# A change to a kernel

A Trainium2 kernel in raw Bass. Each change is traced through the code before it is run; then its result is given, and at the end why.

## The inputs

From the reference program:

~~~python
kernel_name = 'mk_xattn_ffn_d1_seqx_r8_71bc03'
~~~

The reference program's inputs, by name, type and shape:

~~~text
x: float32 [16, 128, 128]
ctx_1024: float32 [16, 128, 128]
L0_xattn_Wq: float32 [8, 64]
L0_xattn_bq: float32 [64]
L0_xattn_Wk: float32 [8, 64]
L0_xattn_bk: float32 [64]
L0_xattn_Wv: float32 [8, 64]
L0_xattn_bv: float32 [64]
L0_xattn_Wo: float32 [1024, 128]
L0_xattn_bo: float32 [128]
L0_ffn_router_w: float32 [128, 8]
L0_ffn_wv: float32 [8, 128, 512]
L0_ffn_sv: float32 [8, 1, 512]
L0_ffn_w: float32 [8, 128, 512]
L0_ffn_s: float32 [8, 1, 512]
L0_ffn_w1: float32 [8, 512, 128]
L0_ffn_s1: float32 [8, 1, 128]
~~~

## The kernel

This version passes the check below. Parts that the changes do not touch are left out, as marked.

~~~python
from contextlib import ExitStack
import concourse.bass as bass
from concourse import mybir
ALU = mybir.AluOpType
ACT = mybir.ActivationFunctionType
AX_X = mybir.AxisListType.X
F32 = mybir.dt.float32
I32 = mybir.dt.int32
U32 = mybir.dt.uint32
P = 128
NT = 16
G = 4
NG = NT // G
H = 16
HD = 8
DK = 64
E = 8
F = 512
FC = F // P
TOP = 2
ROWW = P + 2
TOKENS = NT * P
REGION = TOKENS + P
TILES = (TOP * TOKENS + E * (P - 1)) // P
SPARE = TOP * G
assert SPARE >= TILES - TOP * TOKENS // P
EARLY_G = NG // 2
EARLY = -(-(TOP * TOKENS * EARLY_G // NG - E * (P - 1)) // P)
LEFT = TILES - EARLY
assert REGION % P == 0
ROWS = E * REGION + SPARE * P
NOWHERE = 1 << 20
XB = 12
EPS = 1e-5
SCALE = DK ** -0.5
def xattn_moe_kernel(nc, x, ctx, Wq, bq, Wk, bk, Wv, bv, Wo, bo, router_w, wv, sv, w, s, w1, s1, out):
    stack = ExitStack()
    with stack:
        def sb(name, shape, dt=F32):
            return stack.enter_context(nc.sbuf_tensor(name, shape, dt))
        def sem(name):
            return stack.enter_context(nc.semaphore(name))
        bank = [stack.enter_context(nc.psum_tensor(f"bank{i}", [P, 512], F32)) for i in range(8)]
        halves = {"at": 256}
        def in_bank7(*shape):
            many = 1
            for n in shape:
                many *= n
            at = slice(halves["at"], halves["at"] + many)
            halves["at"] += many
            assert halves["at"] <= 512
            if len(shape) == 1:
                return bank[7][:, at]
            return bank[7][:, at].rearrange("p (a b) -> p a b", a=shape[0])
        expert_col, best = in_bank7(G, E), in_bank7(G)
        r_sum, r_inv, place = in_bank7(G), in_bank7(G), in_bank7(TOP, G)
        routed = nc.dram_tensor("routed", [ROWS, ROWW], F32, kind="Internal").ap()
        expert_out = nc.dram_tensor("expert_out", [TOP * TOKENS, P], F32, kind="Internal").ap()
        ident = sb("ident", [P, P])
        ones = sb("ones", [P, P])
        before = sb("before", [P, P])
# ... lines 62 to 83 left out
        out_biasT = sb("out_biasT", [P, HD])
        q_proj = sb("q_proj", [P, HD + 1, H])
        wq_sum = sb("wq_sum", [DK, 1])
        o_proj = sb("o_proj", [P, P])
        router = sb("router", [P, E])
        x_sb = sb("x_sb", [P, NT, P])
        ctx_sb = sb("ctx_sb", [P, NT, P])
        ctx_ig = sb("ctx_ig", [P, NT, HD, H])
        stats = sb("stats", [P, NT, 6])
        mv = sb("mv", [P, NT, 2])
        rstd = sb("rstd", [P, NT])
        shift = sb("shift", [P, NT])
        vtmp = sb("vtmp", [P, NT])
        xn = sb("xn", [P, 2, P])
        xnT = sb("xnT", [P, G, P])
        qk = sb("qk", [P, 2, HD, H * H])
        neg_max = sb("neg_max", [P, 2, H])
        scoresT = sb("scoresT", [P, 2, P])
        shifted = sb("shifted", [P, 2, H, H])
        probs = sb("probs", [P, 2, H, H])
        rowsum = sb("rowsum", [P, 2, H])
        rowinv = sb("rowinv", [P, 2, H])
        pv = sb("pv", [P, 2, H, H, HD])
        zT = sb("zT", [P, 2, P])
        mv2 = sb("mv2", [P, NT, 2])
        vtmp2 = sb("vtmp2", [P, G])
        centre2 = sb("centre2", [P, G])
        root_p = sb("root_p", [P, G])
        sum2 = sb("sum2", [P, NT])
        squares = sb("squares", [P, 2, P])
        rstd2 = sb("rstd2", [P, G])
# ... lines 115 to 160 left out
        got = [pv[:, g // 2, (g % 2) * HD:(g % 2 + 1) * HD, :, :].rearrange("p g h i -> p (g h i)")
               for g in range(NG)]
        fin = qk[:, :, :, :].rearrange("p a (q i) s -> p (a q) (i s)", q=2)
        ld_small, ld_wo, ld_bo, ld_router, ld_sv = (sem(n) for n in (
            "ld_small", "ld_wo", "ld_bo", "ld_router", "ld_sv"))
        ld_x = [sem(f"ld_x{g}") for g in range(NG)]
        ld_ctx = [sem(f"ld_ctx{g}") for g in range(NG)]
        ld_wv, ld_wg, ld_gs, ld_w1, ld_s1 = (sem(n) for n in ("ld_wv", "ld_wg", "ld_gs", "ld_w1", "ld_s1"))
        pool_set = sem("pool_set")
        setup_pe, setup_dve, setup_step = sem("setup_pe"), sem("setup_dve"), sem("setup_step")
        ln1_mv, ln1_rstd, ln1_shift = sem("ln1_mv"), sem("ln1_rstd"), sem("ln1_shift")
        ln1_eps, ln1_centre = sem("ln1_eps"), sem("ln1_centre")
        ln1_stats = sem("ln1_stats")
        ctx_turned = sem("ctx_turned")
        xn_ready, xnT_psum, xnT_ready = sem("xn_ready"), sem("xnT_psum"), sem("xnT_ready")
        q_psum, qk_ready = sem("q_psum"), sem("qk_ready")
        sT_psum, sT_ready = sem("sT_psum"), sem("sT_ready")
        s_psum, max_ready, s_shifted = sem("s_psum"), sem("max_ready"), sem("s_shifted")
        p_ready, sum_ready, inv_ready, p_normed = (sem(n) for n in ("p_ready", "sum_ready", "inv_ready", "p_normed"))
        pv_pool, pv_dve = sem("pv_pool"), sem("pv_dve")
        zT_psum, zT_ready, o_psum, x2_ready = (sem(n) for n in ("zT_psum", "zT_ready", "o_psum", "x2_ready"))
        sv_ready, bias_psum = sem("sv_ready"), sem("bias_psum")
        w1_scaled = sem("w1_scaled")
        mean2_ready = sem("mean2_ready")
        mv2_ready, eps2_ready, rstd2_ready, centre2_ready, shift2_ready = (
            sem(n) for n in ("mv2_ready", "eps2_ready", "rstd2_ready", "centre2_ready", "shift2_ready"))
        xn2_ready, carry_ready, meta_ready = sem("xn2_ready"), sem("carry_ready"), sem("meta_ready")
        rows_ready, xn2T_psum, xn2T_ready, logits_psum = (
            sem(n) for n in ("rows_ready", "xn2T_psum", "xn2T_ready", "logits_psum"))
        logits_shifted, logits_exp, picked_ready, gates_ready, rank_psum, pos_ready = (
            sem(n) for n in ("logits_shifted", "logits_exp", "picked_ready", "gates_ready", "rank_psum", "pos_ready"))
        route_step = sem("route_step")
        scattered = [[sem(f"scattered{g}_{b}") for b in range(2)] for g in range(NG)]
        counts_psum, counts_read, table_step, early_ready, table_ready, spared = (
            sem(n) for n in ("counts_psum", "counts_read", "table_step", "early_ready", "table_ready", "spared"))
        ends_ready, pool_table, left_ready = sem("ends_ready"), sem("pool_table"), sem("left_ready")
        prefilled = [sem(f"prefilled{g}") for g in range(NG)]
        xs_loaded = [sem(f"xs_loaded{b}") for b in range(XB)]
        y_sent = [sem(f"y_sent{b}") for b in range(XB)]
        xsT_psum, xsT_ready, gate_psum, val_psum = (
            sem(n) for n in ("xsT_psum", "xsT_ready", "gate_psum", "val_psum"))
        g_tile_ready, v_tile_ready = sem("g_tile_ready"), sem("v_tile_ready")
        act_ready, hid_ready, y_psum, yo_ready = (sem(n) for n in ("act_ready", "hid_ready", "y_psum", "yo_ready"))
        CHUNKS = [(0, 4), (4, 4), (8, 4), (12, 3), (15, 1)]
        got_rows = [sem(f"got_rows{n}") for n in range(len(CHUNKS))]
        pair_sum, fin_ready, stored = sem("pair_sum"), sem("fin_ready"), sem("stored")
        POOL_SET, EPS_SET = 17, 8
        SHARES = {3: 4, 6: 8, 7: 6, 10: 8, 11: 6}
        assert sum(SHARES.values()) == E * FC
        AHEAD = 2
        POOL_KEYS = 11
        NORM, LOGITS, PLACES = 6, 7, 8
        EARLY_TABLE = EARLY_G * G + 3
        POOL_TILES = NT - 2
        def sends(n):
            return {9: 2, 10: 3, 11: 5, 12: G * TOP} if n < EARLY_G - 1 else {9: 2, 11: G * TOP}
        def tile_at(g, j, lag):
            t = g * G + (AHEAD + j - lag)
            if isinstance(t, int) and not 0 <= t < NT:
                return None
            return t, (AHEAD + j - lag) % 2
        def quarter_of(j, lag):
            return (AHEAD + j - lag) % G
        def q_bank(b):
            return bank[1 + 4 * b]
        def group_at(g, j, lag):
            if (AHEAD + j - lag) % G:
                return None
            n = g + (AHEAD + j - lag) // G
            return None if isinstance(n, int) and not 0 <= n < NG else (n,)
        def picked_at(n):
            return picked_of[n % 2][:, :, 1:].rearrange("p e t -> p t e")
        def carry_at(n):
            return picked_of[n % 2][:, :, 0]
        def set_of(n):
            return (0, 1, 0, 2)[n]
        def second_on(t):
            return not isinstance(t, int) or t >= 2
        def first_on(t):
            return not isinstance(t, int) or t >= 1
        STEADY = range(-G, NT - AHEAD)
        def got_of(t0, many):
            return got[t0 // G][:, t0 % G * TOP * P:(t0 % G + many) * TOP * P].rearrange("p (t n) -> p t n", t=many)
        def values(eng, t, b, g0, g1):
            many = g1 - g0
            keys = ctx_sb[:, t, :].rearrange("p (g i) -> p g i", g=H)
            return eng.tensor_tensor(pv[:, b, g0:g1, :, :],
                                     probs[:, b, :, g0:g1].rearrange("p h g -> p g h").unsqueeze(3).to_broadcast([P, many, H, HD]),
                                     keys[:, g0:g1, :].unsqueeze(2).to_broadcast([P, many, H, HD]), ALU.mult)
        def landed(eng, n):
            for half in scattered[n]:
                eng.wait_ge(half, 16 * G * TOP // 2)
        full = (TILES - 3) // XB
        assert TILES - 3 == full * XB
        def ffn_steps(eng, ffn, first):
            for k in range(first, XB):
                ffn(0, k)
            with eng.Fori(1, full) as i:
                for k in range(XB):
                    ffn(i, k)
            for k in range(2):
                ffn(full, k)
        def y_bank(t, c):
            return bank[5] if isinstance(t, int) and t == 1 else bank[5 + c % 2]
        def ffn_tile(i, k, ahead, stages):
            if ahead not in stages:
                return None
            c = 1 + k + ahead
            if isinstance(i, int) and not 0 <= i * XB + c < TILES:
                return None
            return i * XB + c, c, i
        def uses(i, c):
            return i + (c // XB + 1)
        def experts_of(eng, table, at, many):
            table(eng.tensor_tensor_scan(tile_end[:, :], ones[:, 0:E], n_tiles[:, :], 0.0, ALU.mult, ALU.add))
            table(eng.tensor_tensor(passed[:, 0:many, :], tile_no[:, 0:many, :],
                                    tile_end[:, :].unsqueeze(1).to_broadcast([P, many, E]), ALU.is_ge))
            table(eng.tensor_reduce(tile_e[:, at], passed[:, 0:many, :], AX_X, ALU.add))
            table(eng.tensor_scalar(w_off[:, at], tile_e[:, at], float(E - 1), float(F), ALU.min, ALU.mult))
            table(eng.tensor_scalar(s_off[:, at], tile_e[:, at], float(E - 1), float(P), ALU.min, ALU.mult))
        def jumps_of(eng, table, at, many):
            table(eng.tensor_tensor(jumps[:, 0:many, :], passed[:, 0:many, :],
                                    jump[:, :].unsqueeze(1).to_broadcast([P, many, E]), ALU.mult))
            table(eng.tensor_reduce(tile_row[:, at], jumps[:, 0:many, :], AX_X, ALU.add))
        twice = lambda w: w.unsqueeze(1).to_broadcast([w.shape[0], 2, DK])
        SMALL = ((q9[0:HD, :], Wq), (k9[0:HD, :], Wk), (q9[HD:HD + 1, :], bq.unsqueeze(0)),
                 (v9[0:HD, :].rearrange("p (a v) -> p a v", a=2), twice(Wv)), (k9[HD:HD + 1, :], bk.unsqueeze(0)),
                 (v9[HD:HD + 1, :].rearrange("p (a v) -> p a v", a=2), twice(bv.unsqueeze(0))))
        with nc.Block() as block:
            @block.sync
            def _(sp):
# ... lines 292 to 310 left out
                def load(i, c):
                    if not (isinstance(i, int) and i == 0):
                        sp.wait_ge(y_sent[c], 16 * i)
                    r0 = sp.value_load(row_off[0:1, bass.ds(i * XB + c, 1)], min_val=0, max_val=ROWS - P)
                    sp.dma_start(xs[:, c, :], routed[bass.ds(r0, P), :]).then_inc(xs_loaded[c], 16)
                blocks = routed[0:E * REGION, :].rearrange("(e q) w -> e q w", e=E)
                for n in range(NG):
                    rows = blocks[:, n * G * P:(n + 1) * G * P, :].rearrange("e (p r) w -> p e (r w)", p=P)
                    sp.dma_start(rows, pad_rows[:, :, :].rearrange("p r w -> p (r w)").unsqueeze(1).to_broadcast([P, E, G * ROWW])).then_inc(
                        prefilled[n], 16)
                sp.wait_ge(early_ready, 1)
# ... lines 322 to 350 left out
            def _(pool):
                last_row, last_dest = pool.to_reg(ROWS - 1), pool.to_reg(TOP * TOKENS - 1)
                steps = [0]
                def built(ins):
                    steps[0] += 1
                    ins.then_inc(pool_set, 1)
                    pool.wait_ge(pool_set, steps[0])
# ... lines 358 to 384 left out
                def spare_tile(n):
                    r0 = E * REGION + n * P
                    pool.dma_start(routed[r0:r0 + P, :], pad_rows[:, 0, :]).then_inc(spared, 16)
# ... lines 388 to 400 left out
                def second_rstd(n, first=0, end=G, done=None):
                    done = n + 1 if done is None else done
                    at, of = slice(n * G + first, n * G + end), slice(first, end)
                    pool.wait_ge(mv2_ready, n * G + end)
                    pool.tensor_tensor(vtmp2[:, of], mv2[:, at, 1], eps[:, of], ALU.add).then_inc(eps2_ready, 1)
                    pool.wait_ge(eps2_ready, done)
                    pool.tensor_tensor(rstd2[:, of], vtmp2[:, of], minus_half[:, of], ALU.pow).then_inc(rstd2_ready, 1)
                    pool.tensor_tensor(centre2[:, of], mv2[:, at, 0], root_p[:, of], ALU.mult).then_inc(centre2_ready, 1)
                    pool.wait_ge(rstd2_ready, done)
                    pool.wait_ge(centre2_ready, done)
                    pool.tensor_tensor(shift2[:, of], centre2[:, of], rstd2[:, of], ALU.mult).then_inc(shift2_ready, 1)
                def step(g, j):
                    if a := group_at(g, j, NORM):
                        second_rstd(a[0])
                    a = tile_at(g, j, 1)
                    if a and a[0] < POOL_TILES:
                        t, b = a
                        if t % G == 0:
                            pool.wait_ge(ld_ctx[t // G], 16)
                        pool.wait_ge(p_normed, t + 1)
                        if second_on(t):
                            pool.wait_ge(zT_psum, t - 1)
                        values(pool, t, b, 0, POOL_KEYS).then_inc(pv_pool, 1)
                    for lag in range(PLACES + 1, PLACES + 1 + G):
                        if a := group_at(g, j, lag):
                            to_send = sends(a[0])
                            if lag in to_send:
                                scatters(a[0], max([0] + [to_send[m] for m in to_send if m < lag]), to_send[lag])
# ... lines 429 to 445 left out
                def table(ins):
                    done[0] += 1
                    ins.then_inc(pool_table, 1)
                    pool.wait_ge(pool_table, done[0])
# ... lines 450 to 466 left out
                def left_table():
                    table(pool.tensor_scalar(early_end[:, 1:], tile_end[:, :], float(EARLY), None, ALU.min))
                    table(pool.tensor_tensor(early[:, 0:E], early_end[:, 1:], early_end[:, 0:E], ALU.subtract))
                    table(pool.tensor_scalar(jump_left[:, :], early[:, 1:], float(P), float(REGION), ALU.mult, ALU.add))
                    pool.tensor_scalar(left_no[:, :], tile_no[:, 0:LEFT, 0], early[:, 0:1], None,
                                       ALU.add).then_inc(left_ready, 1)
# ... lines 473 to 481 left out
                for t in range(TILES):
# ... lines 483 to 485 left out
                    pool.indirect_dma_start(
                        out=expert_out[:, :],
                        out_offset=bass.IndirectOffsetOnAxis(ap=xs_i[:, t % XB, P:P + 1], axis=0),
                        in_=yo[:, t % XB, :], in_offset=None,
                        bounds_check=last_dest, oob_is_err=False).then_inc(y_sent[t % XB], 16)
            @block.scalar
            def _(act):
# ... lines 493 to 498 left out
                act.dma_start(wo_sb[:, :, :], Wo.rearrange("(c p) n -> p c n", p=P)).then_inc(ld_wo, 16)
                act.dma_start(out_bias[HD:HD + 1, :], bo.unsqueeze(0)).then_inc(ld_bo, 16)
                act.dma_start(sv_rows[:, :], sv.rearrange("e a (c p) -> (e a c) p", p=P)).then_inc(ld_sv, 16)
                act.dma_start(router[:, :], router_w).then_inc(ld_router, 16)
                def turn(g):
                    at = slice(g * G, g * G + G)
                    act.wait_ge(ld_ctx[g], 16)
                    nc.scalar.copy(ctx_ig[:, at, :, :],
                                   ctx_sb[:, at, :].rearrange("p t (h i) -> p t i h", h=H)).then_inc(ctx_turned, 1)
                def load_gelu():
                    nc.scalar.activation(pause_act[:, :], eps[:, 0:1], ACT.Gelu_apprx_tanh)
                def step(g, j):
                    if a := tile_at(g, j, 1):
                        exponentials(a[0])
                    if a := tile_at(g, j, 3):
                        residual(a[0])
                        second_mean(a[0])
                        second_squares(a[0])
                    if a := group_at(g, j, LOGITS):
                        normed(a[0], G // 2)
                    if a := tile_at(g, j, 0):
                        t, b = a
                        act.wait_ge(sT_psum, t + 1)
                        if first_on(t):
                            act.wait_ge(s_psum, t)
                        nc.scalar.copy(scoresT[:, :, :].rearrange("p c t -> p (c t)"),
                                       bank[2][:, 0:2 * P]).then_inc(sT_ready, 1)
                    for n, turns in enumerate(((-1, 0), (-1, 3), (0, 0), (0, 1))):
                        if (g, j) == turns:
                            turn(n)
                    if a := group_at(g, j, LOGITS):
                        turned(a[0])
                    if a := group_at(g, j, PLACES):
                        logits_exponentials(a[0])
                        rows_but_gates(a[0])
                    if a := tile_at(g, j, -2):
                        t, b = a
                        act.wait_ge(xnT_psum, t + 1)
                        if t >= G:
                            act.wait_ge(s_psum, t - (G - 1))
                        nc.scalar.copy(xnT[:, quarter_of(j, -2), :], bank[0][:, 0:P]).then_inc(xnT_ready, 1)
                    if g * G + j in SHARES:
                        value_scales(g * G + j)
                    if a := group_at(g, j, NORM):
                        normed(a[0], 0, G // 2)
                    if a := tile_at(g, j, 2):
                        z_turned(a[0])
                    if a := tile_at(g, j, -3):
                        first_normed(a[0])
                    if a := group_at(g, j, PLACES):
                        gates_in(a[0])
                def value_scales(now):
                    if now == min(SHARES):
                        act.wait_ge(ld_w1, 16)
                        act.wait_ge(sv_ready, 1)
                    first = sum(SHARES[n] for n in SHARES if n < now)
                    for c in range(first, first + SHARES[now]):
                        chunk = w1_sb[:, c * P:c * P + P]
                        nc.scalar.activation(chunk, chunk, ACT.Copy, scale=sv_col[:, c:c + 1]).then_inc(w1_scaled, 1)
                def first_normed(t):
                    if t % G == 0:
                        act.wait_ge(ln1_shift, t // G + 1)
                    if second_on(t):
                        act.wait_ge(xnT_psum, t - 1)
                    nc.scalar.activation(xn[:, t % 2, :], x_sb[:, t, :], ACT.Identity, scale=rstd[:, t:t + 1],
                                         bias=shift[:, t:t + 1]).then_inc(xn_ready, 1)
                def z_turned(t):
                    if t == 0:
                        act.wait_ge(bias_psum, 1)
                        nc.scalar.copy(bias_col[:, :], bank[6][:, 64:65])
                    act.wait_ge(zT_psum, t + 1)
                    if second_on(t):
                        act.wait_ge(o_psum, t - 1)
                    nc.scalar.copy(zT[:, t % 2, :], bank[4][:, 0:P]).then_inc(zT_ready, 1)
                def residual(t):
                    act.wait_ge(o_psum, t + 1)
                    nc.scalar.activation(x_sb[:, t, :], bank[4][:, P:2 * P], ACT.Copy,
                                         accum_out=sum2[:, t:t + 1]).then_inc(x2_ready, 1)
                def second_mean(t):
                    act.wait_ge(x2_ready, t + 1)
                    nc.scalar.activation(mv2[:, t, 0:1], sum2[:, t:t + 1], ACT.Copy,
                                         scale=-float(P) ** -1.5).then_inc(mean2_ready, 1)
                def second_squares(t):
                    act.wait_ge(mean2_ready, t + 1)
                    nc.scalar.activation(squares[:, t % 2, :], x_sb[:, t, :], ACT.Square, scale=float(P) ** -0.5,
                                         bias=mv2[:, t, 0:1], accum_out=mv2[:, t, 1:2]).then_inc(mv2_ready, 1)
                def gates_in(n):
                    rows, gates = rows_of[set_of(n)], gates_of[set_of(n)]
                    act.wait_ge(gates_ready, n + 1)
                    nc.scalar.copy(rows[:, :, :, P + 1], gates[:, :, :]).then_inc(meta_ready, 1)
                def exponentials(t):
                    act.wait_ge(s_shifted, t + 1)
                    if second_on(t):
                        act.wait_ge(pv_pool, t - 1)
                        act.wait_ge(pv_dve, t - 1)
                    nc.scalar.activation(probs[:, t % 2, :, :], shifted[:, t % 2, :, :], ACT.Exp).then_inc(p_ready, 1)
                def normed(n, first=0, end=G, done=None):
                    act.wait_ge(shift2_ready, n + 1 if done is None else done)
                    act.wait_ge(rows_ready, (n + 1) * TOP)
                    act.wait_ge(xn2T_psum, n + 1)
                    for m in range(first, end):
                        t = n * G + m
                        nc.scalar.activation(xn2[:, m, :], x_sb[:, t, :], ACT.Identity, scale=rstd2[:, m:m + 1],
                                             bias=shift2[:, m:m + 1]).then_inc(xn2_ready, 1)
                def turned(n):
                    act.wait_ge(xn2T_psum, n + 2)
                    act.wait_ge(logits_psum, n + 1)
                    nc.scalar.copy(xn2T[:, :, :].rearrange("p t n -> p (t n)"), bank[6][:, :]).then_inc(xn2T_ready, 1)
                def rows_but_gates(n):
                    act.wait_ge(xn2_ready, n * G + G)
                    rows = rows_of[set_of(n)]
                    rows_i = rows[:, :, :, :].bitcast(I32)
                    if n == 2:
                        landed(act, 0)
                    for k in range(TOP):
                        nc.scalar.copy(rows[:, :, k, 0:P], xn2[:, :, :]).then_inc(rows_ready, 1)
                    nc.scalar.copy(rows_i[:, :, :, P], dest[:, bass.ds(n * G, G), :]).then_inc(meta_ready, 1)
                def logits_exponentials(n):
                    act.wait_ge(logits_shifted, n + 1)
                    nc.scalar.activation(r3[:, :, :], r2[:, :, :], ACT.Exp).then_inc(logits_exp, 1)
                def value_weights(t, c):
                    if isinstance(t, int) and t == 0:
                        act.wait_ge(early_ready, 1)
                        act.wait_ge(ld_wv, 16)
                    if isinstance(t, int) and t == EARLY:
                        act.wait_ge(table_ready, 1)
                    at = act.value_load(w_off[0:1, bass.ds(t, 1)], min_val=0, max_val=(E - 1) * F)
                    if second_on(t):
                        act.wait_ge(val_psum, t - 1)
                    nc.scalar.copy(v_tile[:, c % 2, :], v_sb[:, bass.ds(at, F)]).then_inc(v_tile_ready, 1)
                def rows_turned(t, c):
                    act.wait_ge(xsT_psum, t + 1)
                    nc.scalar.copy(xsT[:, c % 2, :], bank[0][:, 0:P]).then_inc(xsT_ready, 1)
                def gelu(t, c):
                    act.wait_ge(gate_psum, t + 1)
                    if second_on(t):
                        act.wait_ge(hid_ready, t - 1)
                    nc.scalar.activation(act_sb[:, c % 2, :], bank[1 + c % 2][:, :],
                                         ACT.Gelu_apprx_tanh).then_inc(act_ready, 1)
                def ffn(i, k):
                    if a := ffn_tile(i, k, 2, (2,)):
                        value_weights(*a[:2])
                        rows_turned(*a[:2])
                    if a := ffn_tile(i, k, 1, (1,)):
                        gelu(*a[:2])
# ... lines 644 to 691 left out
            def _(pe):
                pe.sem_inc(logits_psum, 1)
                pe.sem_inc(xn2T_psum, 1)
                def keep_warm(many):
                    for _ in range(many):
                        nc.tensor.matmul(bank[7][:, 0:P], ident[:, :], ident[:, :], start=True, stop=True)
# ... lines 698 to 701 left out
                nc.tensor.transpose(bank[0][0:DK, 16:17 + HD], k9[:, :], ident[0:HD + 1, 0:HD + 1])
                nc.tensor.transpose(bank[0][:, 32:33 + HD], v9[:, :], ident[0:HD + 1, 0:HD + 1]).then_inc(setup_pe, 1)
                keep_warm(6)
                pe.wait_ge(setup_dve, 1)
                nc.tensor.matmul(bank[1][:, 0:HD + 1], qT_rep[:, :, :].rearrange("p h i -> p (h i)"), kT[:, :],
                                 start=True, stop=True)
                nc.tensor.matmul(bank[1][:, 16:17 + HD], bq_rep[:, :], kT[:, :], start=True, stop=True).then_inc(setup_pe, 1)
                keep_warm(4)
                pe.wait_ge(setup_dve, 2)
                def value_product():
                    pe.wait_ge(ld_sv, 16)
                    nc.tensor.transpose(bank[6][:, 0:E * FC], sv_rows[:, :], ident[0:E * FC, 0:E * FC])
                    pe.wait_ge(ld_wo, 16)
                    many = 2 * HD + 1
                    for c in range(HD):
                        mm = nc.tensor.matmul(bank[4][:, c * many:(c + 1) * many], wo_sb[:, c, :], wv2[:, :],
                                              start=True, stop=True)
                    mm.then_inc(setup_pe, 1)
                def value_turned():
                    pe.wait_ge(setup_dve, 4)
                    nc.tensor.transpose(bank[7][:, 0:P], o_projT[:, :], ident[:, :])
                    nc.tensor.transpose(bank[7][0:HD, P:2 * P], out_biasT[:, :], ident[:, :]).then_inc(setup_pe, 1)
                def step(g, j):
                    t_now = g * G + j
                    if a := tile_at(g, j, -1):
                        t, b = a
                        pe.wait_ge(xnT_ready, t + 1)
                        if second_on(t):
                            pe.wait_ge(qk_ready, t - 1)
                        elif t == 0:
                            pe.wait_ge(setup_dve, 3)
                        nc.tensor.matmul(q_bank(b)[:, 0:P], xnT[:, quarter_of(j, -1), :],
                                         q_proj[:, 0:HD, :].rearrange("p i h -> p (i h)"),
                                         start=True, stop=True).then_inc(q_psum, 1)
                    if isinstance(g, int) and (g, j) == (-1, AHEAD):
                        value_product()
                    if a := tile_at(g, j, -2):
                        t, b = a
                        pe.wait_ge(xn_ready, t + 1)
                        if first_on(t):
                            pe.wait_ge(xnT_ready, t)
                        nc.tensor.transpose(bank[0][:, 0:P], xn[:, b, :], ident[:, :]).then_inc(xnT_psum, 1)
                        if isinstance(t, int) and t < 2:
                            keep_warm(2)
                    if a := tile_at(g, j, 0):
                        t, b = a
                        if first_on(t):
                            pe.wait_ge(sT_ready, t)
                        pe.wait_ge(qk_ready, t + 1)
                        for c in range(2):
                            part = bank[2][:, c * P:(c + 1) * P]
                            for i in range(HD):
                                mm = nc.tensor.matmul(part, qk[:, b, i, c * P:(c + 1) * P], ident[:, :],
                                                      start=(i == 0), stop=(i == HD - 1), is_transpose=True)
                        mm.then_inc(sT_psum, 1)
                    if a := group_at(g, j, LOGITS):
                        second_turn(a[0])
                    if a := tile_at(g, j, 0):
                        t, b = a
                        if first_on(t):
                            pe.wait_ge(s_shifted, t)
                        nc.tensor.matmul(bank[3][:, 0:H * H], xnT[:, quarter_of(j, 0), :],
                                         q_proj[:, HD, :].unsqueeze(2).to_broadcast([P, H, H]), start=True, stop=False)
                    if a := group_at(g, j, PLACES):
                        places(a[0])
                    if a := tile_at(g, j, 2):
                        value_sum(a[0])
                    if a := tile_at(g, j, 0):
                        t, b = a
                        pe.wait_ge(sT_ready, t + 1)
                        for c in range(2):
                            mm = nc.tensor.matmul(bank[3][:, c * P:(c + 1) * P], scoresT[:, c, :], ident[:, :],
                                                  start=False, stop=(c == 1), is_transpose=True)
                        mm.then_inc(s_psum, 1)
                    if a := group_at(g, j, LOGITS):
                        router_product(a[0])
                    if a := tile_at(g, j, 2):
                        output_sum(a[0])
                    if t_now == EARLY_TABLE:
                        counts(EARLY_G)
                    if isinstance(g, int) and (g, j) == (-1, 3):
                        value_turned()
                    if isinstance(g, int) and (g, j) == (0, G - 1):
                        pe.wait_ge(ld_router, 16)
                def value_sum(t):
                    if not first_on(t):
                        pe.wait_ge(sv_ready, 1)
                        pe.wait_ge(ld_bo, 16)
                        nc.tensor.matmul(bank[6][:, 64:65], out_bias[:, :], ones[0:HD + 1, 0:1],
                                         start=True, stop=True).then_inc(bias_psum, 1)
                    pe.wait_ge(pv_dve, t + 1)
                    if t < POOL_TILES:
                        pe.wait_ge(pv_pool, t + 1)
                    if first_on(t):
                        pe.wait_ge(x2_ready, t)
                    for key in range(H):
                        if t == NT - 1 and key == H // 2:
                            pe.wait_ge(pv_dve, NT + 1)
                        mm = nc.tensor.matmul(bank[4][:, 0:P], pv[:, t % 2, key, :, :].rearrange("p h i -> p (h i)"), ident[:, :],
                                              start=(key == 0), stop=(key == H - 1), is_transpose=True)
                    mm.then_inc(zT_psum, 1)
                def output_sum(t):
                    pe.wait_ge(zT_ready, t + 1)
                    o = bank[4][:, P:2 * P]
                    nc.tensor.matmul(o, zT[:, t % 2, :], o_proj[:, :], start=True, stop=False)
                    nc.tensor.matmul(o, bias_col[:, :].to_broadcast([P, P]), ident[:, :], start=False, stop=False,
                                     is_transpose=True)
                    nc.tensor.matmul(o, ident[:, :], x_sb[:, t, :], start=False, stop=True).then_inc(o_psum, 1)
                def second_turn(n):
                    pe.wait_ge(xn2T_ready, n + 1)
                    for m in range(G):
                        pe.wait_ge(xn2_ready, n * G + (m + 1))
                        mm = nc.tensor.transpose(bank[6][:, m * P:m * P + P], xn2[:, m, :], ident[:, :])
                    mm.then_inc(xn2T_psum, 1)
                def router_product(n):
                    pe.wait_ge(xn2T_ready, n + 2)
                    pe.wait_ge(pos_ready, n + 1)
                    if n == EARLY_G:
                        pe.wait_ge(counts_read, 1)
                    for m in range(G):
                        mm = nc.tensor.matmul(bank[7][:, m * E:m * E + E], xn2T[:, m, :], router[:, :],
                                              start=True, stop=True)
                    mm.then_inc(logits_psum, 1)
                def places(n):
                    pe.wait_ge(picked_ready, n + 1)
                    rank = bank[7][:, 64:64 + G * E]
                    nc.tensor.matmul(rank, before[:, :], picked_at(n), start=True, stop=False)
                    nc.tensor.matmul(rank, ones[:, :], runs[:, :, 0:G].rearrange("p e t -> p t e"),
                                     start=False, stop=True).then_inc(rank_psum, 1)
                def counts(groups):
                    pe.wait_ge(carry_ready, groups)
                    pe.wait_ge(pos_ready, groups + 1)
                    nc.tensor.matmul(bank[7][:, 128:128 + E], ones[:, :], carry_at(groups), start=True, stop=True).then_inc(counts_psum, 1)
                found = {}
                def weights_of(t):
                    if isinstance(t, int) and t in (0, EARLY):
                        pe.wait_ge(early_ready if t == 0 else table_ready, 1)
                    return pe.value_load(w_off[0:1, bass.ds(t, 1)], min_val=0, max_val=(E - 1) * F)
                def turn_rows(t, c, r):
                    pe.wait_ge(xs_loaded[c % XB], uses(r, c) * 16)
                    if first_on(t):
                        pe.wait_ge(xsT_ready, t)
                    nc.tensor.transpose(bank[0][:, 0:P], xs[:, c % XB, 0:P], ident[:, :]).then_inc(xsT_psum, 1)
                def products(t, c, ahead=True):
                    pe.wait_ge(g_tile_ready, t + 1)
                    pe.wait_ge(v_tile_ready, t + 1)
# ... lines 848 to 850 left out
                    elif t == 0:
                        pe.wait_ge(s_shifted, NT)
                    elif t == 1:
                        pe.wait_ge(x2_ready, NT)
                    for psum, weights, ready in ((bank[1 + c % 2], g_tile, gate_psum), (bank[3 + c % 2], v_tile, val_psum)):
                        for n in range(FC):
                            mm = nc.tensor.matmul(psum[:, n * P:n * P + P], weights[:, c % 2, n * P:n * P + P],
                                                  xsT[:, c % 2, :], start=True, stop=True)
                        mm.then_inc(ready, 1)
                    if ahead:
                        found[c] = weights_of(t)
                def down(t, c):
# ... lines 863 to 872 left out
                    for n in range(FC):
                        mm = nc.tensor.matmul(y_bank(t, c)[:, 0:P], hid[:, c % 2, n * P:n * P + P],
                                              w1_sb[:, bass.ds(y_at + n * P, P)], start=(n == 0), stop=(n == FC - 1))
                    mm.then_inc(y_psum, 1)
                def ffn(i, k):
                    if a := ffn_tile(i, k, 2, (2,)):
                        turn_rows(*a)
                    if a := ffn_tile(i, k, 1, (1,)):
                        products(*a[:2], ahead=k + 1 < XB)
                    if a := ffn_tile(i, k, 0, (0,)):
                        down(*a[:2])
# ... lines 884 to 914 left out
            def _(dve):
                v = nc.vector
                chain = [0]
                def small(ins):
                    chain[0] += 1
                    ins.then_inc(setup_step, 1)
                    dve.wait_ge(setup_step, chain[0])
# ... lines 922 to 927 left out
                def statistics(g):
                    dve.wait_ge(ld_x[g], 16)
                    for t in range(g * G, g * G + G):
                        v.bn_stats(stats[:, t, :], x_sb[:, t, :]).then_inc(ln1_stats, 1)
                    for t in range(g * G, g * G + G):
                        dve.wait_ge(ln1_stats, t + 1)
                        v.bn_aggr(mv[:, t, :], stats[:, t, :]).then_inc(ln1_mv, 1)
# ... lines 935 to 952 left out
                v.scalar_tensor_tensor(q_proj[:, :, :], bank[1][:, 16:17 + HD].unsqueeze(2).to_broadcast([P, HD + 1, H]),
                                       SCALE / P, q_proj[:, :, :], ALU.mult, ALU.add).then_inc(setup_dve, 1)
                for n in range(1, 2):
                    statistics(n)
                def projection_parts():
                    dve.wait_ge(setup_pe, 3)
                    parts = bank[4][:, 0:HD * (2 * HD + 1)].rearrange("p (c n) -> p c n", c=HD)
                    v.tensor_copy(o_projT[:, :].rearrange("p (c n) -> p c n", c=HD), parts[:, :, 0:2 * HD])
                    v.tensor_copy(out_biasT[:, :], parts[:, :, 2 * HD]).then_inc(setup_dve, 1)
                def output_projection():
                    dve.wait_ge(setup_pe, 4)
                    v.tensor_copy(out_bias[0:HD, :], bank[7][0:HD, P:2 * P])
                    v.tensor_copy(expert_col, expert_no[:, :, :])
                    v.tensor_copy(o_proj[:, :], bank[7][:, 0:P])
                    v.tensor_copy(sv_col[:, :], bank[6][:, 0:E * FC]).then_inc(sv_ready, 1)
                CHAIN = 15
                def step(g, j):
                    if a := tile_at(g, j, 0):
                        t, b = a
                        if isinstance(t, int) and t in (0, G):
                            dve.wait_ge(ctx_turned, 1 if t == 0 else NG)
                        dve.wait_ge(q_psum, t + 1)
                        if second_on(t):
                            dve.wait_ge(sT_psum, t - 1)
                        v.tensor_tensor(qk[:, b, :, :].rearrange("p i (h g) -> p i h g", h=H),
                                        q_bank(b)[:, 0:P].rearrange("p (i h) -> p i h", i=HD).unsqueeze(3).to_broadcast([P, HD, H, H]),
                                        ctx_ig[:, t, :, :].unsqueeze(2).to_broadcast([P, HD, H, H]),
                                        ALU.mult).then_inc(qk_ready, 1)
                    if a := tile_at(g, j, 1):
                        if a[0] == 0:
                            projection_parts()
                            for n in range(2, NG):
                                statistics(n)
                        maximum(a[0])
                        if a[0] == 1:
                            output_projection()
                    if a := group_at(g, j, PLACES):
                        choices(a[0])
                    if a := tile_at(g, j, 2):
                        value_share(a[0])
                    if a := tile_at(g, j, 1):
                        normalise(a[0])
                    if a := group_at(g, j, PLACES):
                        positions(a[0])
                    if g * G + j == EARLY_TABLE + 1:
                        early_counts()
                def maximum(t):
                    b = t % 2
                    dve.wait_ge(s_psum, t + 1)
                    scores = bank[3][:, 0:H * H].rearrange("p (h g) -> p h g", h=H)
                    v.tensor_reduce(neg_max[:, b, :], scores, AX_X, ALU.max, negate=True).then_inc(max_ready, 1)
                    dve.wait_ge(max_ready, t + 1)
                    if second_on(t):
                        dve.wait_ge(p_ready, t - 1)
                    v.tensor_tensor(shifted[:, b, :, :], scores,
                                    neg_max[:, b, :].unsqueeze(2).to_broadcast([P, H, H]), ALU.add).then_inc(s_shifted, 1)
                def value_share(t, first=POOL_KEYS, end=H):
                    dve.wait_ge(p_normed, t + 1)
                    if second_on(t):
                        dve.wait_ge(zT_psum, t - 1)
                    values(v, t, t % 2, first, end).then_inc(pv_dve, 1)
                def normalise(t):
                    b = t % 2
                    dve.wait_ge(p_ready, t + 1)
                    v.tensor_reduce(rowsum[:, b, :], probs[:, b, :, :], AX_X, ALU.add).then_inc(sum_ready, 1)
                    dve.wait_ge(sum_ready, t + 1)
                    v.reciprocal(rowinv[:, b, :], rowsum[:, b, :]).then_inc(inv_ready, 1)
                    dve.wait_ge(inv_ready, t + 1)
                    v.tensor_tensor(probs[:, b, :, :], probs[:, b, :, :],
                                    rowinv[:, b, :].unsqueeze(2).to_broadcast([P, H, H]), ALU.mult).then_inc(p_normed, 1)
                def wide(x):
                    return x.unsqueeze(2).to_broadcast
# ... lines 1025 to 1051 left out
                def positions(n):
# ... lines 1053 to 1059 left out
                    v.tensor_tensor(slot_of[:, :, :, :], pick[:, :, :, :],
                                    rank.unsqueeze(1).to_broadcast([P, TOP, G, E]), ALU.mult).then_inc(route_step, 1)
                    dve.wait_ge(route_step, n * CHAIN + 12)
                    v.reciprocal(r_inv, r_sum).then_inc(route_step, 1)
# ... lines 1064 to 1070 left out
                def table(ins):
                    tab[0] += 1
                    ins.then_inc(table_step, 1)
                    dve.wait_ge(table_step, tab[0])
                in_bank = bank[7][:, 128:128 + E]
                most = EARLY_G * G
                def early_counts():
                    dve.wait_ge(counts_psum, 1)
                    v.tensor_tensor(over[:, :, 0:most], in_bank.unsqueeze(2).to_broadcast([P, E, most]),
                                    tile_edges[:, :, 1:most + 1], ALU.is_ge).then_inc(counts_read, 1)
                    dve.wait_ge(counts_read, 1)
                    table(v.tensor_reduce(n_tiles[:, :], over[:, :, 0:most], AX_X, ALU.add))
                    table(v.tensor_tensor_scan(tile_end[:, :], ones[:, 0:E], n_tiles[:, :], 0.0, ALU.mult, ALU.add))
                    v.tensor_tensor(marks[:, 0, :, :], tile_no[:, 0:EARLY, :],
                                    tile_end[:, :].unsqueeze(1).to_broadcast([P, EARLY, E]), ALU.is_ge).then_inc(ends_ready, 1)
                late = slice(EARLY, TILES)
                def late_tiles():
                    dve.wait_ge(counts_psum, 2)
                    dve.wait_ge(left_ready, 1)
                    table(v.tensor_tensor(over[:, :, :], in_bank.unsqueeze(2).to_broadcast([P, E, NT]),
                                          tile_edges[:, :, :], ALU.is_gt))
                    table(v.tensor_reduce(n_tiles[:, :], over[:, :, :], AX_X, ALU.add))
                    table(v.scalar_tensor_tensor(jump[:, :], n_tiles[:, :], -float(P), jump_left[:, :], ALU.mult, ALU.add))
                    table(v.tensor_tensor(n_tiles[:, :], n_tiles[:, :], early[:, 0:E], ALU.subtract))
                def late_experts():
                    experts_of(v, table, late, LEFT)
                def late_rows():
                    jumps_of(v, table, late, LEFT)
                    v.scalar_tensor_tensor(row_off[:, late], left_no[:, :], float(P), tile_row[:, late],
                                           ALU.mult, ALU.add).then_inc(table_ready, 1)
                def gate_weights(t, c):
                    if isinstance(t, int) and t == 0:
                        dve.wait_ge(early_ready, 1)
                        dve.wait_ge(ld_wg, 16)
                        dve.wait_ge(ld_gs, 16)
                    at = dve.value_load(w_off[0:1, bass.ds(t, 1)], min_val=0, max_val=(E - 1) * F)
                    if second_on(t):
                        dve.wait_ge(gate_psum, t - 1)
                    v.tensor_tensor(g_tile[:, c % 2, :], g_sb[:, bass.ds(at, F)], g_scale[:, bass.ds(at, F)],
                                    ALU.mult).then_inc(g_tile_ready, 1)
                def hidden(t, c):
                    dve.wait_ge(val_psum, t + 1)
                    dve.wait_ge(act_ready, t + 1)
                    if second_on(t):
                        dve.wait_ge(y_psum, t - 1)
                    v.tensor_tensor(hid[:, c % 2, :], bank[3 + c % 2][:, :], act_sb[:, c % 2, :],
                                    ALU.mult).then_inc(hid_ready, 1)
                def gated(t, c):
                    if isinstance(t, int) and t == 0:
                        dve.wait_ge(ld_s1, 16)
                    off = dve.value_load(s_off[0:1, bass.ds(t, 1)], min_val=0, max_val=(E - 1) * P)
                    dve.wait_ge(y_psum, t + 1)
                    v.scalar_tensor_tensor(yo[:, c % XB, :], y_bank(t, c)[:, 0:P], xs[:, c % XB, P + 1:P + 2],
                                           s1_sb[:, bass.ds(off, P)], ALU.mult, ALU.mult).then_inc(yo_ready, 1)
                def ffn(i, k):
                    if a := ffn_tile(i, k, 2, (2,)):
                        gate_weights(*a[:2])
                    if a := ffn_tile(i, k, 1, (1,)):
                        hidden(*a[:2])
                    if a := ffn_tile(i, k, 0, (0,)):
                        gated(*a[:2])
# ... lines 1132 to 1164 left out
                for n, (t0, many) in enumerate(CHUNKS):
# ... lines 1166 to 1168 left out
                    part = fin[:, t0 // G, first:first + many * P].rearrange("p (t d) -> p t d", t=many)
                    v.tensor_tensor(part, two[:, :, 0, :], two[:, :, 1, :], ALU.add).then_inc(pair_sum, 1)
                    dve.wait_ge(pair_sum, n + 1)
                    at = x_sb[:, t0:t0 + many, :]
                    v.tensor_tensor(at, at, part, ALU.add).then_inc(fin_ready, 1)
_INS = ['x', 'ctx_1024', 'L0_xattn_Wq', 'L0_xattn_bq', 'L0_xattn_Wk', 'L0_xattn_bk', 'L0_xattn_Wv', 'L0_xattn_bv',
        'L0_xattn_Wo', 'L0_xattn_bo', 'L0_ffn_router_w', 'L0_ffn_wv', 'L0_ffn_sv', 'L0_ffn_w', 'L0_ffn_s',
        'L0_ffn_w1', 'L0_ffn_s1']
_OUTS = [((16, 128, 128), 'float32')]
def kernel(**inputs):
# ... lines 1179 to 1184 left out
    for name in _INS:
        a = _np.ascontiguousarray(inputs[name])
        arrays[f"in_{name}_dram"] = a
        args.append(nc.dram_tensor(f"in_{name}_dram", a.shape, _mybir.dt.from_np(a.dtype), kind="ExternalInput").ap())
    for i, (shape, dtype) in enumerate(_OUTS):
        dt = _mybir.dt.from_np(_np.dtype(dtype))
        args.append(nc.dram_tensor(f"out_{i}_dram", shape, dt, kind="ExternalOutput").ap())
    xattn_moe_kernel(nc, *args)
    r = _run(nc, [arrays], core_ids=[0])
    got = tuple(r.results[0][f"out_{i}_dram"] for i in range(len(_OUTS)))
    return got[0]
~~~

## The check

Each version is built for the chip and then run in the instruction-level simulator with its race detector on. The run must end, and the outputs must be finite and agree with the reference within bounds. A version can fail by a data race, a semaphore race, a deadlock, NaN or inf, wrong values, a read of memory that it has not written, or a refusal by the build. The simulator fills memory that was never written with NaN and refuses most reads of bytes that still belong to an earlier tile. The race detector takes semaphore waits and drains, with what follows from them, as order. Queue order serves between TensorE's matmuls and transposes, except in the row-tile case below; on another engine it does not order a compute instruction's write after an earlier compute instruction's read, whatever the distance. It also counts as data races, when nothing orders them, two engines on one PSUM bank and 32-partition quadrant, reads included; two matmuls from different row tiles of one tiling mode into one bank and quadrant; and two Pool instructions in which different Q7 cores both read or both write the same 16 partitions, the cores being counted from each operand's start partition. A wait on an engine's compute instruction covers its earlier compute instructions. Most reads of SBUF or PSUM bytes last written under another tensor's name are refused, padding included.

## Change 1, to the kernel above

~~~diff
--- before.py
+++ after.py
@@ -96,6 +96,7 @@
         vtmp = sb("vtmp", [P, NT])
         xn = sb("xn", [P, 2, P])
         xnT = sb("xnT", [P, G, P])
+        key_bias = sb("key_bias", [P, 2, H])
         qk = sb("qk", [P, 2, HD, H * H])
         neg_max = sb("neg_max", [P, 2, H])
         scoresT = sb("scoresT", [P, 2, P])
@@ -173,7 +174,7 @@
         ln1_stats = sem("ln1_stats")
         ctx_turned = sem("ctx_turned")
         xn_ready, xnT_psum, xnT_ready = sem("xn_ready"), sem("xnT_psum"), sem("xnT_ready")
-        q_psum, qk_ready = sem("q_psum"), sem("qk_ready")
+        q_psum, qk_ready, key_bias_ready = sem("q_psum"), sem("qk_ready"), sem("key_bias_ready")
         sT_psum, sT_ready = sem("sT_psum"), sem("sT_ready")
         s_psum, max_ready, s_shifted = sem("s_psum"), sem("max_ready"), sem("s_shifted")
         p_ready, sum_ready, inv_ready, p_normed = (sem(n) for n in ("p_ready", "sum_ready", "inv_ready", "p_normed"))
@@ -545,6 +546,8 @@
                         z_turned(a[0])
                     if a := tile_at(g, j, -3):
                         first_normed(a[0])
+                    if a := tile_at(g, j, -1):
+                        key_biases(*a)
                     if a := group_at(g, j, PLACES):
                         gates_in(a[0])
                 def value_scales(now):
@@ -555,6 +558,11 @@
                     for c in range(first, first + SHARES[now]):
                         chunk = w1_sb[:, c * P:c * P + P]
                         nc.scalar.activation(chunk, chunk, ACT.Copy, scale=sv_col[:, c:c + 1]).then_inc(w1_scaled, 1)
+                def key_biases(t, b):
+                    act.wait_ge(q_psum, t + 1)
+                    if second_on(t):
+                        act.wait_ge(sT_psum, t - 1)
+                    nc.scalar.copy(key_bias[:, b, :], q_bank(b)[:, P:P + H]).then_inc(key_bias_ready, 1)
                 def first_normed(t):
                     if t % G == 0:
                         act.wait_ge(ln1_shift, t // G + 1)
@@ -728,10 +736,11 @@
                         pe.wait_ge(xnT_ready, t + 1)
                         if second_on(t):
                             pe.wait_ge(qk_ready, t - 1)
+                            pe.wait_ge(key_bias_ready, t - 1)
                         elif t == 0:
                             pe.wait_ge(setup_dve, 3)
-                        nc.tensor.matmul(q_bank(b)[:, 0:P], xnT[:, quarter_of(j, -1), :],
-                                         q_proj[:, 0:HD, :].rearrange("p i h -> p (i h)"),
+                        nc.tensor.matmul(q_bank(b)[:, 0:P + H], xnT[:, quarter_of(j, -1), :],
+                                         q_proj[:, :, :].rearrange("p i h -> p (i h)"),
                                          start=True, stop=True).then_inc(q_psum, 1)
                     if isinstance(g, int) and (g, j) == (-1, AHEAD):
                         value_product()
@@ -747,31 +756,30 @@
                         t, b = a
                         if first_on(t):
                             pe.wait_ge(sT_ready, t)
-                        pe.wait_ge(qk_ready, t + 1)
+                        pe.wait_ge(key_bias_ready, t + 1)
                         for c in range(2):
+                            if c == 0:
+                                pe.wait_ge(qk_ready, t + 1)
                             part = bank[2][:, c * P:(c + 1) * P]
                             for i in range(HD):
-                                mm = nc.tensor.matmul(part, qk[:, b, i, c * P:(c + 1) * P], ident[:, :],
-                                                      start=(i == 0), stop=(i == HD - 1), is_transpose=True)
+                                nc.tensor.matmul(part, qk[:, b, i, c * P:(c + 1) * P], ident[:, :],
+                                                 start=(i == 0), stop=False, is_transpose=True)
+                            mm = nc.tensor.matmul(part, key_bias[:, b, c * H // 2:(c + 1) * H // 2].unsqueeze(2).to_broadcast([P, H // 2, H]),
+                                                  ident[:, :], start=False, stop=True, is_transpose=True)
                         mm.then_inc(sT_psum, 1)
                     if a := group_at(g, j, LOGITS):
                         second_turn(a[0])
-                    if a := tile_at(g, j, 0):
-                        t, b = a
-                        if first_on(t):
-                            pe.wait_ge(s_shifted, t)
-                        nc.tensor.matmul(bank[3][:, 0:H * H], xnT[:, quarter_of(j, 0), :],
-                                         q_proj[:, HD, :].unsqueeze(2).to_broadcast([P, H, H]), start=True, stop=False)
                     if a := group_at(g, j, PLACES):
                         places(a[0])
                     if a := tile_at(g, j, 2):
                         value_sum(a[0])
                     if a := tile_at(g, j, 0):
                         t, b = a
+                        if first_on(t):
+                            pe.wait_ge(s_shifted, t)
                         pe.wait_ge(sT_ready, t + 1)
                         for c in range(2):
-                            mm = nc.tensor.matmul(bank[3][:, c * P:(c + 1) * P], scoresT[:, c, :], ident[:, :],
-                                                  start=False, stop=(c == 1), is_transpose=True)
+                            mm = nc.tensor.transpose(bank[3][:, c * P:(c + 1) * P], scoresT[:, c, :], ident[:, :])
                         mm.then_inc(s_psum, 1)
                     if a := group_at(g, j, LOGITS):
                         router_product(a[0])
~~~

### Trace

1. The hunks in order.
 - `key_bias = sb("key_bias", [P, 2, H])`: a new SBUF tensor, 2*16*4 = 128 bytes per partition.
 - `key_bias_ready`: a new semaphore.
 - ScalarE `step`: `key_biases(*a)` at lag -1, after `first_normed` and before `gates_in`.
 - `key_biases(t, b)`: waits `q_psum` and `sT_psum`, copies `q_bank(b)[:, P:P + H]` to `key_bias[:, b, :]`, increments `key_bias_ready`.
 - PE projection: output widened from 128 to 144 columns of bank 1 or 5, moving operand now all 9 rows of `q_proj`, extra wait on `key_bias_ready`.
 - PE bank 2 group: a wait on `key_bias_ready`, the wait on `qk_ready` moved inside the loop, and a ninth accumulating transpose of the broadcast `key_bias`.
 - PE bank 3: the seed matmul is removed, its `s_shifted` wait moves down, and the accumulating transposes become plain ones.

2. Arithmetic of the move. Previously bank 3 received `xnT.T @ q_proj[:, HD, :]` broadcast over g, then the transposed scores. Now the projection output is ordered (i h), so columns 128 to 143 are i = 8, the 16 key-bias values. Half c takes heads `c * H // 2` to `(c + 1) * H // 2`, which are 0..8 for c = 0 and 8..16 for c = 1. Broadcasting to `[P, 8, 16]` gives 128 columns in (h g) order, the order of `qk`'s last axis. The sum reaches `scoresT` and then bank 3, so the value is the same.

3. Operand legality. 144 fp32 columns fit one 2 KiB bank. ScalarE may read fp32 from PSUM and write SBUF. `q_proj[:, :, :]` is 9*16 = 144 adjacent elements. A zero-step stationary operand with `is_transpose=True` already stands in `output_sum` as `bias_col[:, :].to_broadcast([P, P])`. All outputs are fp32. The contraction and output dimensions of the ninth transpose are 128 by 128. Nothing here is refused on the printed lines.

4. Accumulation bits in banks 2 and 3. In bank 2, for c = 0, i = 0 has `start=True`, which by the Trainium skill's PSUM page clears the bits of the whole bank. The c = 0 group is complete, all nine writes, before c = 1 starts. The clear touches bits and not data, so columns 0..127 keep their sum. In bank 3, each transpose overwrites its own 128 columns, and nothing accumulates afterwards. Both banks come out right.

5. First writes of `key_bias`. PE waits `key_bias_ready >= t + 1` before it reads slot b. For t = 0 that is the copy in `key_biases(0, 0)`, which fills all 16 columns on 128 partitions. The copy's source, columns 128..143 of bank 1, is written by the projection of tile 0, counted by `q_psum` = 1. No unwritten byte is read.

6. Reuse of `key_bias` and of the projection banks. ScalarE overwrites slot b for tile t after `sT_psum >= t - 1`, which says tile t-2's bank 2 group has finished. PE overwrites `q_bank(b)` for tile t after `qk_ready >= t - 1` and `key_bias_ready >= t - 1`, so both readers of tile t-2 are finished. For t = 2: both at 1, both from tile 0. For t = 15: both at 14, both from tile 13. Write after read is covered against both engines.

7. Removed seed matmul. Its wait was `pe.wait_ge(s_shifted, t)`. It now stands before the bank 3 transposes, still ahead of the first PE write to bank 3 for tile t. `maximum(t - 1)` on VectorE supplies it after `s_psum >= t`. The read of `xnT` that went with the seed also goes, so ScalarE's `act.wait_ge(s_psum, t - (G - 1))` before rewriting an `xnT` quarter stays sufficient for the projection, which precedes it.

8. Deadlock. `key_biases(t)` runs in the step where lag -1 is t. With `AHEAD` = 2, tile 0 falls at (g, j) = (-1, 1). It needs the projection of tile 0, which PE issues first in its own step (-1, 1), waiting for `xnT_ready >= 1` from ScalarE's step (-1, 0). PE's bank 2 group for tile 0 falls at (-1, 2), after ScalarE's (-1, 1). A middle tile 6 repeats this: projection and copy at (0, 3), bank 2 group at (1, 0). The moved `s_shifted` wait sits behind `value_sum`, whose `pv_dve` for the older tile comes later in VectorE's step than the `maximum` that supplies `s_shifted`, so it adds no cycle. No cycle shows.

9. Neighbours of the new copy on the other engines: who else touches bank 1 or 5 while it runs? VectorE's `step` reads `q_bank(b)[:, 0:P]` for the same tile in the `qk` product, guarded by `dve.wait_ge(q_psum, t + 1)`, `dve.wait_ge(sT_psum, t - 1)` and, at t = 0 or 4, `ctx_turned`. ScalarE reads `q_bank(b)[:, P:P + H]` guarded by `act.wait_ge(q_psum, t + 1)` and `act.wait_ge(sT_psum, t - 1)`. These are different columns of one bank, on all 128 partitions, thus all four quadrants. The Trainium skill's PSUM page states that a ScalarE read with a VectorE read on one bank and quadrant collides even at disjoint columns, and the check counts reads.

10. Is the pair ordered indirectly? For t = 0: ScalarE's copy is at (-1, 1), needing `q_psum >= 1`. VectorE's product needs `q_psum >= 1` and `ctx_turned >= 1`. The increment of `ctx_turned` is `turn(0)` at (-1, 0), issued before the copy, so reaching 1 says nothing of the copy. ScalarE never waits `qk_ready`, and its waits before the copy at (-1, 1) concern `pool_set`, `xnT_psum`, `ln1_shift`, `q_psum` and the context load, none of which follows `qk(0)`. No chain in either direction.

11. For a middle tile, t = 6: VectorE's `p_ready >= 5` from the preceding `normalise(4)` comes from `exponentials(4)`, which ScalarE issues at (0, 3) before `key_biases(6)` in that same step. So it does not cover the copy. In the other direction, `scoresT` for tile 5 waits `sT_psum >= 6`, which follows `qk_ready >= 6`, that is tile 5's product and not tile 6's. For t = 4, `ctx_turned >= 4` comes from `turn(3)` at (0, 1), again ahead of `key_biases(4)` within that step. For t = 15, the pair on bank 5 is open in the same way.

12. PE joins the two readers only afterwards: the bank 2 group waits `key_bias_ready >= t + 1` and `qk_ready >= t + 1`. That orders both before PE's next use and leaves them unordered to each other. The finding of step 9 stands for every tile. The left-out lines of `choices` and `positions` run after `qk(0)` and cannot order tile 0.

13. Forecast. Values, first writes, bank reuse and waiting cycles all close. What remains is two engines, ScalarE and VectorE, reading bank 1 (or 5) in the same quadrants after the same `q_psum` increment, with no wait between them. It is met at the first tile, so the forecast is a data race on a PSUM bank.

Verdict before the run: it fails with a data race (chance of passing: 4 in 100).

### Result

The version was refused by the build.

~~~text
AssertionError: matmul: the stationary operand (lhsT) lowers to [[32, 128], [1, 8], [0, 16]], which must be a [K, M] pattern with exactly one free dimension (got 3 dims including the partition dim); slice or rearrange lhsT so its free dims merge (the compiler back end: "RHS AP can only have one free dimension")
  line 1200, in kernel: xattn_moe_kernel(nc, *args)
  line 699, in xattn_moe_kernel: @block.tensor
  line 893, in _: step(t // G, t % G)
  line 767, in step: mm = nc.tensor.matmul(part, key_bias[:, b, c * H // 2:(c + 1) * H // 2].unsqueeze(2).to_broadcast([P, H // 2, H]),
~~~

## Trying a fix

The build refuses the ninth transpose of the bank 2 group. In `[[32, 128], [1, 8], [0, 16]]`, 32 is the row of `key_bias` (2*16 elements), 128 its partitions, 8 the heads of half c at step 1, and 16 the repeats at step 0. Those two free dims cannot merge, unlike `bias_col`'s single one. The added `unsqueeze(2).to_broadcast([P, H // 2, H])` sets it off. A repair can store the repeats, giving a contiguous 128-column stationary slice. Behind it stands the collision of steps 9 to 12: ScalarE's copy and VectorE's product read the same projection bank. Expanding the bias on VectorE cures both: one engine reads the bank, under the product's existing waits. Waiting for `qk_ready` on ScalarE would also order them, but would tie its step to a later VectorE step.

~~~diff
--- before.py
+++ after.py
@@ -97,5 +97,5 @@
         xn = sb("xn", [P, 2, P])
         xnT = sb("xnT", [P, G, P])
-        key_bias = sb("key_bias", [P, 2, H])
+        key_bias = sb("key_bias", [P, 2, H * H])
         qk = sb("qk", [P, 2, HD, H * H])
         neg_max = sb("neg_max", [P, 2, H])
@@ -547,6 +547,4 @@
                     if a := tile_at(g, j, -3):
                         first_normed(a[0])
-                    if a := tile_at(g, j, -1):
-                        key_biases(*a)
                     if a := group_at(g, j, PLACES):
                         gates_in(a[0])
@@ -559,9 +557,4 @@
                         chunk = w1_sb[:, c * P:c * P + P]
                         nc.scalar.activation(chunk, chunk, ACT.Copy, scale=sv_col[:, c:c + 1]).then_inc(w1_scaled, 1)
-                def key_biases(t, b):
-                    act.wait_ge(q_psum, t + 1)
-                    if second_on(t):
-                        act.wait_ge(sT_psum, t - 1)
-                    nc.scalar.copy(key_bias[:, b, :], q_bank(b)[:, P:P + H]).then_inc(key_bias_ready, 1)
                 def first_normed(t):
                     if t % G == 0:
@@ -765,5 +758,5 @@
                                 nc.tensor.matmul(part, qk[:, b, i, c * P:(c + 1) * P], ident[:, :],
                                                  start=(i == 0), stop=False, is_transpose=True)
-                            mm = nc.tensor.matmul(part, key_bias[:, b, c * H // 2:(c + 1) * H // 2].unsqueeze(2).to_broadcast([P, H // 2, H]),
+                            mm = nc.tensor.matmul(part, key_bias[:, b, c * P:(c + 1) * P],
                                                   ident[:, :], start=False, stop=True, is_transpose=True)
                         mm.then_inc(sT_psum, 1)
@@ -983,4 +976,6 @@
                         if second_on(t):
                             dve.wait_ge(sT_psum, t - 1)
+                        v.tensor_copy(key_bias[:, b, :].rearrange("p (h g) -> p h g", h=H),
+                                      q_bank(b)[:, P:P + H].unsqueeze(2).to_broadcast([P, H, H])).then_inc(key_bias_ready, 1)
                         v.tensor_tensor(qk[:, b, :, :].rearrange("p i (h g) -> p i h g", h=H),
                                         q_bank(b)[:, 0:P].rearrange("p (i h) -> p i h", i=HD).unsqueeze(3).to_broadcast([P, HD, H, H]),
~~~

The stationary operand becomes 128 adjacent columns, and VectorE alone reads the projection bank. `sT_psum` still guards reuse of the `key_bias` slot, and one increment per tile keeps `key_bias_ready` equal to t + 1. The tensor grows from 128 to 2048 bytes per partition, whose fit rests partly on left-out allocations. VectorE gains no wait, so no new cycle arises. Left-out users of the banks are the remaining risk, and a pass is expected. Chance of passing: 87 in 100.

The patched version passed the check.

The pass confirms that the expanded `key_bias` slice builds and that the VectorE copy runs clean in the check; the patched version was not run on a chip. The patch cures the refusal. Since both cures came in one try, no run shows the race separately. It gives up the copy's place on ScalarE: VectorE now does it ahead of `qk`. The `key_bias_ready` waits on PE are now redundant beside those on `qk_ready`, whose increment comes later on VectorE.

## Why change 1 failed

The deciding rule comes from the message: the stationary operand must be a [K, M] pattern with exactly one free dimension. The printed operands of the passing kernel kept to it: `qk[:, b, i, c * P:(c + 1) * P]` is one run, and `bias_col[:, :].to_broadcast([P, P])` repeats one column. The two-dimensional broadcast of `q_proj[:, HD, :]` was a moving operand there.

On a chip. The build refuses this version, so no program exists and nothing reaches a chip.

The trace in hindsight. Step 3 went wrong. It passed the operand because a zero-step stationary operand "already stands in `output_sum` as `bias_col[:, :].to_broadcast([P, P])`". That compared only the zero step and not the number of free dimensions, though step 2 had written the shape as `[P, 8, 16]`.

The race of steps 9 to 13 was never tested, since the build stopped first. By the printed waits it looks real, and steps 9 to 12 hold: nothing orders ScalarE's read of the bank against VectorE's. The patched version lacks the pair, because VectorE does both reads. Step 13 erred in naming the race as the first failure, because a build refusal comes before any simulated access.

To carry over. When a broadcast or any other view with several free dimensions becomes the stationary operand of a matmul, lower it to step and count pairs and check that its free dimensions merge into one. A one-column broadcast or a moving-operand broadcast elsewhere does not vouch for it.
